# First full version of the recommender kernel: gathered embeddings, pipelined attention MLP, softmax pooling, batch norm and FFN on hand-placed semaphores

A Trainium2 kernel in raw Bass, reviewed for correctness before it was run.

## The reference

~~~python
import numpy as np
import jax
import jax.numpy as jnp
def _softmax(x, axis=-1):
    return jax.nn.softmax(x, axis=axis)
def _gelu(x):
    return jax.nn.gelu(x, approximate=True)
def _silu(x):
    return jax.nn.silu(x)
def _sigmoid(x):
    return jax.nn.sigmoid(x)
def _layernorm(x, axis=-1, eps=1e-05):
    m = jnp.mean(x, axis=axis, keepdims=True)
    v = jnp.var(x, axis=axis, keepdims=True)
    return (x - m) / jnp.sqrt(v + eps)
def _scatter_add(tgt, idx, src, axis=0):
    return tgt.at[idx].add(src)
def _segment_sum(src, seg, n):
    return jax.ops.segment_sum(src, seg, n)
kernel_name = 'mk_rec_standalone_d1_rec_r8_d6fe87'
def setup_inputs(seed: int=0):
    np.random.seed(seed)
    _w = jnp.asarray
    def _rec_inputs():
        import jax
        import jax.numpy as jnp
        _rk = jax.random.key(seed)
        r_dense_inputs = -0.00608245 + 1.00131 * jax.random.normal(jax.random.fold_in(_rk, 1), (2048, 8), jnp.float32)
        r_sparse_inputs = jnp.stack([jax.random.randint(jax.random.fold_in(jax.random.fold_in(_rk, 2), 0), (2048,), 20, 99981, jnp.int32), jax.random.randint(jax.random.fold_in(jax.random.fold_in(_rk, 2), 1), (2048,), 8, 12498, jnp.int32), jax.random.randint(jax.random.fold_in(jax.random.fold_in(_rk, 2), 2), (2048,), 23, 99994, jnp.int32)], axis=1)
        r_seq_inputs = jax.random.randint(jax.random.fold_in(_rk, 3), (2048, 40, 2), 0, 12500, jnp.int32)
        r_item_inputs = jnp.stack([jax.random.randint(jax.random.fold_in(jax.random.fold_in(_rk, 4), 0), (2048,), 9, 99996, jnp.int32), jax.random.randint(jax.random.fold_in(jax.random.fold_in(_rk, 4), 1), (2048,), 15, 99995, jnp.int32)], axis=1)
        return (r_dense_inputs, r_sparse_inputs, r_seq_inputs, r_item_inputs)
    r_dense_inputs, r_sparse_inputs, r_seq_inputs, r_item_inputs = _rec_inputs()
    def _L0_rec_setup():
        import jax, jax.numpy as jnp
        import numpy as np
        B, L, NB = (1024, 40, 2)
        V, E = (12500, 64)
        NS, ND = (3, 8)
        D = NB * E
        ALL = D + D + (ND + NS * E)
        NEG_INF = -2.0 ** 32 + 1
        BN_EPS = 0.001
        def prelu(x, alpha):
            return jnp.where(x > 0, x, alpha * x)
        key = jax.random.key(seed)
        ks = jax.random.split(key, 20)
        inp = {'dense_inputs': jax.random.normal(ks[0], (B, ND), jnp.float32), 'sparse_inputs': jax.random.randint(ks[1], (B, NS), 0, V), 'seq_inputs': jax.random.randint(ks[2], (B, L, NB), 0, V), 'item_inputs': jax.random.randint(ks[3], (B, NB), 0, V), 'emb_sparse': jax.random.uniform(ks[4], (NS, V, E), jnp.float32, -0.05, 0.05), 'emb_seq': jax.random.uniform(ks[5], (NB, V, E), jnp.float32, -0.05, 0.05), 'att_W1': jax.random.normal(ks[6], (4 * D, 80), jnp.float32) * 0.05, 'att_b1': jnp.zeros((80,), jnp.float32), 'att_W2': jax.random.normal(ks[7], (80, 40), jnp.float32) * 0.05, 'att_b2': jnp.zeros((40,), jnp.float32), 'att_Wf': jax.random.normal(ks[8], (40, 1), jnp.float32) * 0.05, 'att_bf': jnp.zeros((1,), jnp.float32), 'bn_gamma': jnp.ones((ALL,), jnp.float32), 'bn_beta': jnp.zeros((ALL,), jnp.float32), 'bn_mean': jnp.zeros((ALL,), jnp.float32), 'bn_var': jnp.ones((ALL,), jnp.float32), 'ffn_W1': jax.random.normal(ks[9], (ALL, 80), jnp.float32) * 0.05, 'ffn_b1': jnp.zeros((80,), jnp.float32), 'ffn_a1': jnp.full((80,), 0.25, jnp.float32), 'ffn_W2': jax.random.normal(ks[10], (80, 40), jnp.float32) * 0.05, 'ffn_b2': jnp.zeros((40,), jnp.float32), 'ffn_a2': jnp.full((40,), 0.25, jnp.float32), 'out_W': jax.random.normal(ks[11], (40, 1), jnp.float32) * 0.05, 'out_b': jnp.zeros((1,), jnp.float32)}
        return inp
    _L0_rec_all = _L0_rec_setup()
    _L0_rec_in = {k: v for k, v in _L0_rec_all.items() if k in ('emb_sparse', 'emb_seq', 'att_W1', 'att_b1', 'att_W2', 'att_b2', 'att_Wf', 'att_bf', 'bn_gamma', 'bn_beta', 'bn_mean', 'bn_var', 'ffn_W1', 'ffn_b1', 'ffn_a1', 'ffn_W2', 'ffn_b2', 'ffn_a2', 'out_W', 'out_b')}
    del _L0_rec_all
    return {'r_dense_inputs': r_dense_inputs, 'r_sparse_inputs': r_sparse_inputs, 'r_seq_inputs': r_seq_inputs, 'r_item_inputs': r_item_inputs, 'L0_rec_emb_sparse': _L0_rec_in['emb_sparse'], 'L0_rec_emb_seq': _L0_rec_in['emb_seq'], 'L0_rec_att_W1': _L0_rec_in['att_W1'], 'L0_rec_att_b1': _L0_rec_in['att_b1'], 'L0_rec_att_W2': _L0_rec_in['att_W2'], 'L0_rec_att_b2': _L0_rec_in['att_b2'], 'L0_rec_att_Wf': _L0_rec_in['att_Wf'], 'L0_rec_att_bf': _L0_rec_in['att_bf'], 'L0_rec_bn_gamma': _L0_rec_in['bn_gamma'], 'L0_rec_bn_beta': _L0_rec_in['bn_beta'], 'L0_rec_bn_mean': _L0_rec_in['bn_mean'], 'L0_rec_bn_var': _L0_rec_in['bn_var'], 'L0_rec_ffn_W1': _L0_rec_in['ffn_W1'], 'L0_rec_ffn_b1': _L0_rec_in['ffn_b1'], 'L0_rec_ffn_a1': _L0_rec_in['ffn_a1'], 'L0_rec_ffn_W2': _L0_rec_in['ffn_W2'], 'L0_rec_ffn_b2': _L0_rec_in['ffn_b2'], 'L0_rec_ffn_a2': _L0_rec_in['ffn_a2'], 'L0_rec_out_W': _L0_rec_in['out_W'], 'L0_rec_out_b': _L0_rec_in['out_b']}
def reference(r_dense_inputs, r_sparse_inputs, r_seq_inputs, r_item_inputs, L0_rec_emb_sparse, L0_rec_emb_seq, L0_rec_att_W1, L0_rec_att_b1, L0_rec_att_W2, L0_rec_att_b2, L0_rec_att_Wf, L0_rec_att_bf, L0_rec_bn_gamma, L0_rec_bn_beta, L0_rec_bn_mean, L0_rec_bn_var, L0_rec_ffn_W1, L0_rec_ffn_b1, L0_rec_ffn_a1, L0_rec_ffn_W2, L0_rec_ffn_b2, L0_rec_ffn_a2, L0_rec_out_W, L0_rec_out_b):
    import jax
    import jax.numpy as jnp
    def _L0_rec_ref(dense_inputs, sparse_inputs, seq_inputs, item_inputs, emb_sparse, emb_seq, att_W1, att_b1, att_W2, att_b2, att_Wf, att_bf, bn_gamma, bn_beta, bn_mean, bn_var, ffn_W1, ffn_b1, ffn_a1, ffn_W2, ffn_b2, ffn_a2, out_W, out_b):
        import jax, jax.numpy as jnp
        import numpy as np
        B, L, NB = (1024, 40, 2)
        V, E = (12500, 64)
        NS, ND = (3, 8)
        D = NB * E
        ALL = D + D + (ND + NS * E)
        NEG_INF = -2.0 ** 32 + 1
        BN_EPS = 0.001
        def prelu(x, alpha):
            return jnp.where(x > 0, x, alpha * x)
        mask = seq_inputs[:, :, 0] != 0
        other_info = jnp.concatenate([dense_inputs] + [emb_sparse[i][sparse_inputs[:, i]] for i in range(NS)], axis=-1)
        seq_embed = jnp.concatenate([emb_seq[i][seq_inputs[:, :, i]] for i in range(NB)], axis=-1)
        item_embed = jnp.concatenate([emb_seq[i][item_inputs[:, i]] for i in range(NB)], axis=-1)
        q = jnp.broadcast_to(item_embed[:, None, :], seq_embed.shape)
        info = jnp.concatenate([q, seq_embed, q - seq_embed, q * seq_embed], axis=-1)
        h = jax.nn.sigmoid(info @ att_W1 + att_b1)
        h = jax.nn.sigmoid(h @ att_W2 + att_b2)
        logits = (h @ att_Wf + att_bf)[..., 0]
        logits = jnp.where(mask, logits, NEG_INF)
        att = jax.nn.softmax(logits, axis=-1)
        user_info = jnp.einsum('bl,bld->bd', att, seq_embed)
        info_all = jnp.concatenate([user_info, item_embed, other_info], axis=-1)
        info_all = bn_gamma * (info_all - bn_mean) * jax.lax.rsqrt(bn_var + BN_EPS) + bn_beta
        info_all = prelu(info_all @ ffn_W1 + ffn_b1, ffn_a1)
        info_all = prelu(info_all @ ffn_W2 + ffn_b2, ffn_a2)
        return jax.nn.sigmoid(info_all @ out_W + out_b)
    y = _L0_rec_ref(r_dense_inputs, r_sparse_inputs, r_seq_inputs, r_item_inputs, L0_rec_emb_sparse, L0_rec_emb_seq, L0_rec_att_W1, L0_rec_att_b1, L0_rec_att_W2, L0_rec_att_b2, L0_rec_att_Wf, L0_rec_att_bf, L0_rec_bn_gamma, L0_rec_bn_beta, L0_rec_bn_mean, L0_rec_bn_var, L0_rec_ffn_W1, L0_rec_ffn_b1, L0_rec_ffn_a1, L0_rec_ffn_W2, L0_rec_ffn_b2, L0_rec_ffn_a2, L0_rec_out_W, L0_rec_out_b)
    return y
_drawn_inputs = setup_inputs
def setup_inputs(seed=0):
    import zlib
    import numpy as np
    out = dict(_drawn_inputs(seed))
    spreads = {'L0_rec_att_b1': (0.0, 2.0),
     'L0_rec_att_b2': (0.0, 2.0),
     'L0_rec_bn_gamma': (1.0, 0.6),
     'L0_rec_bn_beta': (0.0, 0.8),
     'L0_rec_bn_mean': (0.0, 0.8),
     'L0_rec_bn_var': (1.0, 0.6),
     'L0_rec_ffn_b1': (0.0, 2.0),
     'L0_rec_ffn_a1': (0.25, 0.6),
     'L0_rec_ffn_b2': (0.0, 2.0),
     'L0_rec_ffn_a2': (0.25, 0.6)}
    factors = {'r_dense_inputs': 8.0,
     'L0_rec_emb_sparse': 8.0,
     'L0_rec_emb_seq': 8.0,
     'L0_rec_att_W1': 64.0,
     'L0_rec_att_W2': 64.0,
     'L0_rec_att_Wf': 64.0,
     'L0_rec_ffn_W1': 8.0,
     'L0_rec_ffn_W2': 6.857}
    for name, (base, spread) in spreads.items():
        noise = np.random.default_rng([zlib.crc32(name.encode()), seed]).standard_normal(out[name].shape)
        drawn = base * np.exp(spread * noise) if base else spread * noise
        out[name] = jnp.asarray(drawn.astype(out[name].dtype))
    for name, factor in factors.items():
        out[name] = (out[name] * factor).astype(out[name].dtype)
    return out
~~~

## The kernel

A first version; none has passed the check yet.

The kernel scores 2048 rows in 16 tiles of 128. It gathers history, item and sparse embeddings with indirect DMAs into two half-buffers, so that the next tile's gathers run under the current tile's compute. The attention MLP runs transposed in ten groups of four steps, with the item part of layer 1 computed once per tile and added afterwards. The softmax-weighted history sum runs on the vector engine, batch norm is folded into one scale and shift per feature, and the FFN finishes each tile. All ordering is by explicit counting semaphores inside per-engine loops.

~~~python
from contextlib import ExitStack
import concourse.bass as bass
from concourse import mybir
F32 = mybir.dt.float32
I32 = mybir.dt.int32
ALU = mybir.AluOpType
ACT = mybir.ActivationFunctionType
AX = mybir.AxisListType
P = 128
MASKED = -2.0 ** 32 + 1
BN_EPS = 0.001
def build(nc, dense, sparse, seq, item, emb_sparse, emb_seq, att_w1, att_b1, att_w2, att_b2, att_wf, att_bf,
          bn_gamma, bn_beta, bn_mean, bn_var, ffn_w1, ffn_b1, ffn_a1, ffn_w2, ffn_b2, ffn_a2, out_w, out_b, out):
    ROWS, L, NB = seq.shape
    V, E = emb_seq.shape[1:]
    NS, ND = sparse.shape[1], dense.shape[1]
    D = NB * E
    A1, A2 = att_w2.shape
    H1, H2 = ffn_w2.shape
    TILES = ROWS // P
    PAIRS = TILES // 2
    G = 4
    GROUPS = L // G
    N = G * P
    SEQ, NI = L * NB, L * NB + NB
    NX = NI + NS
    UP = 64
    assert D == P and A2 <= UP and GROUPS == 10 and TILES % 2 == 0
    seq_table = emb_seq.rearrange("n v e -> (n v) e")
    sparse_table = emb_sparse.rearrange("n v e -> (n v) e")
    USER, ITEM, DENSE = (0, D), (D, D), (2 * D, ND)
    SPARSE_A, SPARSE_B = (2 * D + ND, 2 * E), (2 * D + ND + 2 * E, (NS - 2) * E)
    CHUNKS = [USER, ITEM, DENSE, SPARSE_A, SPARSE_B]
    ctx = ExitStack()
    with ctx:
        def sb(name, shape, dt=F32):
            return ctx.enter_context(nc.sbuf_tensor(name, shape, dt))
        def ps(name):
            return ctx.enter_context(nc.psum_tensor(name, [P, 512], F32))
        def sem(name):
            return ctx.enter_context(nc.semaphore(name))
        raw = sb("raw", [P, TILES + 1, NX], I32)
        wrap = sb("wrap", [P, NX])
        table_start = sb("table_start", [P, NX])
        idx = [sb(f"idx{h}", [P, NX], I32) for h in range(2)]
        masked = [sb(f"masked{h}", [P, L], I32) for h in range(2)]
        masked_logit = sb("masked_logit", [P, L])
        hist = sb("hist", [P, 2, L * D])
        items = sb("items", [P, 2, D])
        sparse_rows = sb("sparse_rows", [P, 2, NS * E])
        dense_rows = sb("dense_rows", [P, TILES, ND])
        dense_now = sb("dense_now", [P, ND])
        ident = sb("ident", [P, P])
        w1_raw = sb("w1_raw", [P, 4, A1])
        w1_item = sb("w1_item", [P, A1])
        w1_hist = sb("w1_hist", [P, A1])
        w1_prod = w1_raw[:, 3, :]
        b1 = sb("b1", [A1, 1])
        w2 = sb("w2", [A1, UP])
        b2 = sb("b2", [P, 1])
        wf = sb("wf", [P, 2])
        bf = sb("bf", [P, 1])
        fw1 = sb("fw1", [P, len(CHUNKS), H1])
        fb1 = sb("fb1", [H1, 1])
        fa1 = sb("fa1", [H1, 1])
        fw2 = sb("fw2", [H1, H2])
        fb2 = sb("fb2", [H2, 1])
        fa2 = sb("fa2", [H2, 1])
        ow = sb("ow", [H2, 1])
        ob = sb("ob", [1, 1])
        bn = sb("bn", [P, 4, len(CHUNKS)])
        bn_x = sb("bn_x", [P, 3, len(CHUNKS)])
        std = sb("std", [P, len(CHUNKS)])
        eps = sb("eps", [P, 1])
        bn_scale = sb("bn_scale", [P, len(CHUNKS)])
        bn_shift = sb("bn_shift", [P, len(CHUNKS)])
        hist_t = sb("hist_t", [P, 2, N])
        prod_t = sb("prod_t", [P, 2, N])
        hidden1 = sb("hidden1", [A1, 2, N])
        hidden2 = sb("hidden2", [P, N // 2])
        item_t = sb("item_t", [P, P])
        item_part = sb("item_part", [A1, P])
        logit = sb("logit", [P, L])
        neg_max = sb("neg_max", [P, 1])
        weight = sb("weight", [P, L])
        total = sb("total", [P, 1])
        inv_total = sb("inv_total", [P, 1])
        odd_sum = sb("odd_sum", [P, D])
        user = sb("user", [P, D])
        x = sb("x", [P, len(CHUNKS), P])
        z1 = sb("z1", [H1, P])
        n1 = sb("n1", [H1, P])
        y1 = sb("y1", [H1, P])
        z2 = sb("z2", [H2, P])
        n2 = sb("n2", [H2, P])
        y2 = sb("y2", [H2, P])
        score = sb("score", [1, ROWS])
        turned = [ps(f"turned{s}") for s in range(2)]
        pre1 = [ps(f"pre1{s}") for s in range(2)]
        pre2 = ps("pre2")
        logits = ps("logits")
        small = ps("small")
        sums = ps("sums")
        even_acc, odd_acc = sums[:, 0:D], sums[:, D:2 * D]
        idx_loaded = sem("idx_loaded")
        idx_rest_loaded = sem("idx_rest_loaded")
        att_weights_loaded = sem("att_weights_loaded")
        ffn_weights_loaded = sem("ffn_weights_loaded")
        stored = sem("stored")
        padded = sem("padded")
        dense_ready = sem("dense_ready")
        ident_zeroed = sem("ident_zeroed")
        ident_ready = sem("ident_ready")
        w1_ready = sem("w1_ready")
        bn_step = sem("bn_step")
        bn_ready = sem("bn_ready")
        std_ready = sem("std_ready")
        idx_ready = sem("idx_ready")
        idx_step = sem("idx_step")
        items_landed = [sem(f"items_landed{h}") for h in range(2)]
        sparse_landed = [sem(f"sparse_landed{h}") for h in range(2)]
        group_landed = [sem(f"group_landed{s}") for s in range(2)]
        group_ready = sem("group_ready")
        tile_consumed = sem("tile_consumed")
        group_turned = sem("group_turned")
        group_copied = sem("group_copied")
        product_ready = sem("product_ready")
        layer1_done = sem("layer1_done")
        item_added = sem("item_added")
        hidden1_ready = sem("hidden1_ready")
        layer2_done = sem("layer2_done")
        hidden2_ready = sem("hidden2_ready")
        item_turned = sem("item_turned")
        item_copied = sem("item_copied")
        item_part_done = sem("item_part_done")
        item_part_ready = sem("item_part_ready")
        logits_done = sem("logits_done")
        softmax_step = sem("softmax_step")
        max_ready = sem("max_ready")
        weights_ready = sem("weights_ready")
        sum_step = sem("sum_step")
        user_step = sem("user_step")
        user_ready = sem("user_ready")
        side_turned = sem("side_turned")
        side_copied = sem("side_copied")
        user_turned = sem("user_turned")
        user_copied = sem("user_copied")
        ffn1_done = sem("ffn1_done")
        z1_ready = sem("z1_ready")
        n1_ready = sem("n1_ready")
        y1_ready = sem("y1_ready")
        ffn2_done = sem("ffn2_done")
        z2_ready = sem("z2_ready")
        n2_ready = sem("n2_ready")
        y2_ready = sem("y2_ready")
        score_done = sem("score_done")
        score_ready = sem("score_ready")
        def wait(eng, semaphore, count):
            eng.wait_ge(semaphore, count)
            eng.nop(nofuse=True)
        block = ctx.enter_context(nc.Block())
        @block.sync
        def _(sp):
            seq_t = seq.rearrange("(t p) l n -> p t (l n)", p=P)
            item_tiles = item.rearrange("(t p) n -> p t n", p=P)
            sparse_tiles = sparse.rearrange("(t p) n -> p t n", p=P)
            with nc.allow_non_contiguous_dma(reason="short index rows and vectors by partition"):
                sp.dma_start(raw[:, 0, 0:SEQ], seq_t[:, 0, :]).then_inc(idx_loaded, 16)
                sp.dma_start(raw[:, 0, SEQ:NI], item_tiles[:, 0, :]).then_inc(idx_loaded, 16)
                sp.dma_start(raw[:, 0, NI:NX], sparse_tiles[:, 0, :]).then_inc(idx_loaded, 16)
                sp.dma_start(w1_raw[:, :, :], att_w1.rearrange("(c p) n -> p c n", p=P)).then_inc(att_weights_loaded, 16)
                sp.dma_start(b1[:, :], att_b1.rearrange("(p o) -> p o", o=1)).then_inc(att_weights_loaded, 16)
                sp.wait_ge(padded, 1)
                sp.dma_start(w2[:, 0:A2], att_w2).then_inc(att_weights_loaded, 16)
                for half in range(2):
                    rows = slice(UP * half, UP * half + A2)
                    sp.dma_start(b2[rows, :], att_b2.rearrange("(p o) -> p o", o=1)).then_inc(att_weights_loaded, 16)
                    sp.dma_start(wf[rows, half:half + 1], att_wf).then_inc(att_weights_loaded, 16)
                sp.dma_start(bf[:, :], att_bf.rearrange("(p o) -> p o", o=1).broadcast_to([P, 1]))\
                    .then_inc(att_weights_loaded, 16)
                sp.dma_start(raw[:, 1:TILES, 0:SEQ], seq_t[:, 1:TILES, :]).then_inc(idx_rest_loaded, 16)
                sp.dma_start(raw[:, 1:TILES, SEQ:NI], item_tiles[:, 1:TILES, :]).then_inc(idx_rest_loaded, 16)
                sp.dma_start(raw[:, 1:TILES, NI:NX], sparse_tiles[:, 1:TILES, :]).then_inc(idx_rest_loaded, 16)
                sp.dma_start(dense_rows[:, :, :], dense.rearrange("(t p) n -> p t n", p=P)).then_inc(ffn_weights_loaded, 16)
                for c, (first, k) in enumerate(CHUNKS):
                    sp.dma_start(fw1[0:k, c, :], ffn_w1[first:first + k, :]).then_inc(ffn_weights_loaded, 16)
                    for v, vector in enumerate((bn_gamma, bn_beta, bn_mean, bn_var)):
                        sp.dma_start(bn[0:k, v, c:c + 1], vector[first:first + k].rearrange("(p o) -> p o", o=1))\
                            .then_inc(ffn_weights_loaded, 16)
                for tile, vector in ((fb1, ffn_b1), (fa1, ffn_a1), (fb2, ffn_b2), (fa2, ffn_a2), (ob, out_b)):
                    sp.dma_start(tile[:, :], vector.rearrange("(p o) -> p o", o=1)).then_inc(ffn_weights_loaded, 16)
                sp.dma_start(fw2[:, :], ffn_w2).then_inc(ffn_weights_loaded, 16)
                sp.dma_start(ow[:, :], out_w).then_inc(ffn_weights_loaded, 16)
            sp.wait_ge(score_ready, TILES)
            sp.dma_start(out.rearrange("r o -> o r"), score[:, :]).then_inc(stored, 16)
            sp.wait_ge(stored, 16)
        ATT_LOADS = 16 * 8
        FFN_LOADS = 16 * (1 + 5 * len(CHUNKS) + 7)
        @block.gpsimd
        def _(gp):
            gp.memset(ident[:, :], 0.0).then_inc(ident_zeroed, 1)
            gp.wait_ge(ident_zeroed, 1)
            gp.affine_select(out=ident[:, :], in_=ident[:, :], compare_op=ALU.not_equal, fill=1.0, base=0,
                             pattern=[[-1, P]], channel_multiplier=1).then_inc(ident_ready, 1)
            def gather(rows, table, index, landed):
                gp.indirect_dma_start(rows, None, table, bass.IndirectOffsetOnAxis(ap=index, axis=0)).then_inc(landed, 16)
            with gp.Fori(0, PAIRS) as pair:
                for half in range(2):
                    tile = pair * 2 + half
                    wait(gp, idx_ready, tile + 1)
                    wait(gp, tile_consumed, tile + 1)
                    for n in range(NB):
                        gather(items[:, half, n * E:(n + 1) * E], seq_table, idx[half][:, SEQ + n:SEQ + n + 1],
                               items_landed[half])
                    for g in range(GROUPS):
                        for k in range(G * NB):
                            if g > 0 and k == 6:
                                gp.wait_ge(group_landed[(g - 1) % 2], 16 * G * NB * (tile * (GROUPS // 2) + (g - 1) // 2 + 1))
                                gp.nop(nofuse=True).then_inc(group_ready, 1)
                            c = g * G * NB + k
                            gather(hist[:, half, c * E:(c + 1) * E], seq_table, idx[half][:, c:c + 1], group_landed[g % 2])
                    for n in range(NS):
                        gather(sparse_rows[:, half, n * E:(n + 1) * E], sparse_table, idx[half][:, NI + n:NI + n + 1],
                               sparse_landed[half])
                    gp.wait_ge(group_landed[(GROUPS - 1) % 2], 16 * G * NB * (tile + 1) * (GROUPS // 2))
                    gp.nop(nofuse=True).then_inc(group_ready, 1)
        @block.tensor
        def _(pe):
            pe.sem_inc(tile_consumed, 2)
            pe.wait_ge(ident_ready, 1)
            pe.wait_ge(att_weights_loaded, ATT_LOADS)
            pe.wait_ge(w1_ready, 1)
            with pe.Fori(0, PAIRS) as pair:
                for half in range(2):
                    tile = pair * 2 + half
                    base = tile * GROUPS
                    def turn_group(g):
                        pe.wait_ge(group_ready, base + (g + 1))
                        for j in range(G):
                            step = g * G + j
                            last = nc.tensor.transpose(turned[g % 2][:, j * P:(j + 1) * P],
                                                       hist[:, half, step * D:(step + 1) * D], ident[:, :])
                        last.then_inc(group_turned, 1)
                    def layer1(g):
                        pe.wait_ge(group_copied, base + (g + 1))
                        nc.tensor.matmul(pre1[g % 2][0:A1, :], w1_hist[:, :], hist_t[:, g % 2, :], start=True, stop=False)
                        pe.wait_ge(product_ready, base + (g + 1))
                        nc.tensor.matmul(pre1[g % 2][0:A1, :], w1_prod, prod_t[:, g % 2, :], start=False, stop=True)\
                            .then_inc(layer1_done, 1)
                    def layer2(g):
                        pe.wait_ge(hidden1_ready, base + (g + 1))
                        for k in range(2):
                            last = nc.tensor.matmul(pre2[UP * k:UP * (k + 1), 0:N // 2], w2[:, :],
                                                    hidden1[:, g % 2, k * N // 2:(k + 1) * N // 2], start=True, stop=True)
                        last.then_inc(layer2_done, 1)
                    def logits_of(g):
                        pe.wait_ge(hidden2_ready, base + (g + 1))
                        for j in range(2):
                            last = nc.tensor.matmul(logits[:, g * G + 2 * j:g * G + 2 * j + 2],
                                                    hidden2[:, j * P:(j + 1) * P], wf[:, :], start=True, stop=True)
                        return last
                    pe.wait_ge(items_landed[half], 16 * NB * (pair + 1))
                    nc.tensor.transpose(small[:, 0:P], items[:, half, :], ident[:, :]).then_inc(item_turned, 1)
                    pe.wait_ge(item_copied, tile + 1)
                    nc.tensor.matmul(small[0:A1, P:2 * P], w1_item[:, :], item_t[:, :], start=True, stop=True)\
                        .then_inc(item_part_done, 1)
                    turn_group(0)
                    for g in range(GROUPS):
                        if g + 1 < GROUPS:
                            turn_group(g + 1)
                        layer1(g)
                        if g >= 2:
                            logits_of(g - 2)
                        if g >= 1:
                            layer2(g - 1)
                    logits_of(GROUPS - 2)
                    layer2(GROUPS - 1)
                    logits_of(GROUPS - 1).then_inc(logits_done, 1)
                    pe.wait_ge(ffn_weights_loaded, FFN_LOADS)
                    pe.wait_ge(item_part_ready, tile + 1)
                    pe.wait_ge(sparse_landed[half], 16 * NS * (pair + 1))
                    nc.tensor.transpose(small[:, 0:P], sparse_rows[:, half, 0:2 * E], ident[:, :])
                    nc.tensor.transpose(small[0:SPARSE_B[1], P:2 * P], sparse_rows[:, half, 2 * E:NS * E], ident[:, :])
                    pe.wait_ge(dense_ready, tile + 1)
                    nc.tensor.transpose(small[0:ND, 2 * P:3 * P], dense_now[:, :], ident[:, :])\
                        .then_inc(side_turned, 1)
                    pe.wait_ge(side_copied, tile + 1)
                    pe.wait_ge(user_ready, tile + 1)
                    nc.tensor.transpose(small[:, 3 * P:4 * P], user[:, :], ident[:, :]).then_inc(user_turned, 1)
                    pe.wait_ge(user_copied, tile + 1)
                    pe.sem_inc(tile_consumed, 1)
                    for c, (_, k) in enumerate(CHUNKS):
                        last = nc.tensor.matmul(small[0:H1, 0:P], fw1[0:k, c, :], x[0:k, c, :], start=(c == 0),
                                                stop=(c == len(CHUNKS) - 1))
                    last.then_inc(ffn1_done, 1)
                    pe.wait_ge(y1_ready, tile + 1)
                    nc.tensor.matmul(small[0:H2, 0:P], fw2[:, :], y1[:, :], start=True, stop=True).then_inc(ffn2_done, 1)
                    pe.wait_ge(y2_ready, tile + 1)
                    nc.tensor.matmul(small[0:1, 0:P], ow[:, :], y2[:, :], start=True, stop=True).then_inc(score_done, 1)
                    pe.wait_ge(score_ready, tile + 1)
        @block.scalar
        def _(act):
            act.wait_ge(ffn_weights_loaded, FFN_LOADS)
            act.wait_ge(padded, 1)
            nc.scalar.activation(std[:, :], bn[:, 3, :], ACT.Sqrt, bias=eps[:, :]).then_inc(std_ready, 1)
            act.wait_ge(bn_ready, 1)
            def normalised(c, region):
                k = CHUNKS[c][1]
                return nc.scalar.activation(x[0:k, c, :], region, ACT.Identity, scale=bn_scale[0:k, c:c + 1],
                                            bias=bn_shift[0:k, c:c + 1])
            with act.Fori(0, PAIRS) as pair:
                for half in range(2):
                    tile = pair * 2 + half
                    base = tile * GROUPS
                    def copy_group(g, slot):
                        act.wait_ge(group_turned, base + (g + 1))
                        nc.scalar.copy(hist_t[:, slot, :], turned[slot][:, :]).then_inc(group_copied, 1)
                    def sigmoid1(g, slot):
                        act.wait_ge(item_added, base + (g + 1))
                        nc.scalar.activation(hidden1[:, slot, :], pre1[slot][0:A1, :], ACT.Sigmoid).then_inc(hidden1_ready, 1)
                    def sigmoid2(g):
                        act.wait_ge(layer2_done, base + (g + 1))
                        nc.scalar.activation(hidden2[:, :], pre2[:, 0:N // 2], ACT.Sigmoid, bias=b2[:, :])\
                            .then_inc(hidden2_ready, 1)
                    act.wait_ge(item_turned, tile + 1)
                    nc.scalar.copy(item_t[:, :], small[:, 0:P]).then_inc(item_copied, 1)
                    normalised(1, small[:, 0:P])
                    act.wait_ge(item_part_done, tile + 1)
                    nc.scalar.activation(item_part[:, :], small[0:A1, P:2 * P], ACT.Identity, bias=b1[:, :])\
                        .then_inc(item_part_ready, 1)
                    copy_group(0, 0)
                    copy_group(1, 1)
                    sigmoid1(0, 0)
                    copy_group(2, 0)
                    sigmoid1(1, 1)
                    with act.Fori(0, (GROUPS - 4) // 2) as step:
                        for s in range(2):
                            g = step * 2 + (2 + s)
                            sigmoid2(g - 2)
                            copy_group(g + 1, 1 - s)
                            sigmoid1(g, s)
                    sigmoid2(GROUPS - 4)
                    copy_group(GROUPS - 1, 1)
                    sigmoid1(GROUPS - 2, 0)
                    sigmoid2(GROUPS - 3)
                    sigmoid1(GROUPS - 1, 1)
                    sigmoid2(GROUPS - 2)
                    sigmoid2(GROUPS - 1)
                    act.wait_ge(max_ready, tile + 1)
                    nc.scalar.activation(weight[:, :], logit[:, :], ACT.Exp, bias=neg_max[:, :], accum_out=total[:, :])\
                        .then_inc(weights_ready, 1)
                    act.wait_ge(side_turned, tile + 1)
                    normalised(3, small[:, 0:P])
                    normalised(4, small[0:SPARSE_B[1], P:2 * P])
                    normalised(2, small[0:ND, 2 * P:3 * P]).then_inc(side_copied, 1)
                    act.wait_ge(user_turned, tile + 1)
                    normalised(0, small[:, 3 * P:4 * P]).then_inc(user_copied, 1)
                    act.wait_ge(ffn1_done, tile + 1)
                    nc.scalar.activation(z1[:, :], small[0:H1, 0:P], ACT.Identity, bias=fb1[:, :]).then_inc(z1_ready, 1)
                    act.wait_ge(ffn2_done, tile + 1)
                    nc.scalar.activation(z2[:, :], small[0:H2, 0:P], ACT.Identity, bias=fb2[:, :]).then_inc(z2_ready, 1)
                    wait(act, score_done, tile + 1)
                    nc.scalar.activation(score[:, bass.ds(tile * P, P)], small[0:1, 0:P], ACT.Sigmoid, bias=ob[:, :])\
                        .then_inc(score_ready, 1)
        @block.vector
        def _(dve):
            nc.vector.memset(w2[:, :], 0.0)
            nc.vector.memset(b2[:, :], 0.0)
            nc.vector.memset(wf[:, :], 0.0)
            nc.vector.memset(bn[:, :, :], 1.0)
            nc.vector.memset(raw[:, TILES, :], 0)
            nc.vector.memset(masked_logit[:, :], MASKED)
            nc.vector.memset(eps[:, :], BN_EPS)
            for n in range(NB):
                nc.vector.memset(table_start[:, n:NI:NB], float(n * V))
            for n in range(NS):
                last = nc.vector.memset(table_start[:, NI + n:NI + n + 1], float(n * V))
            last.then_inc(padded, 1)
            dve.wait_ge(padded, 1)
            def row_numbers(tile, half):
                before = tile * 3
                nc.vector.tensor_scalar(wrap[:, :], raw[:, tile, :], 0.0, float(V), ALU.is_lt, ALU.mult).then_inc(idx_step, 1)
                dve.wait_ge(idx_step, before + 1)
                nc.vector.tensor_tensor(wrap[:, :], wrap[:, :], raw[:, tile, :], ALU.add).then_inc(idx_step, 1)
                dve.wait_ge(idx_step, before + 2)
                nc.vector.tensor_scalar(wrap[:, :], wrap[:, :], 0.0, float(V - 1), ALU.max, ALU.min).then_inc(idx_step, 1)
                dve.wait_ge(idx_step, before + 3)
                nc.vector.tensor_tensor(idx[half][:, :], wrap[:, :], table_start[:, :], ALU.add).then_inc(idx_ready, 1)
                nc.vector.tensor_scalar(masked[half][:, :].rearrange("p (g j k) -> p g j k", j=2, k=2),
                                        raw[:, tile, 0:SEQ:NB].rearrange("p (g k j) -> p g j k", k=2, j=2),
                                        0.0, None, ALU.is_equal)
            dve.wait_ge(idx_loaded, 48)
            row_numbers(0, 0)
            dve.wait_ge(att_weights_loaded, ATT_LOADS)
            nc.vector.tensor_tensor(w1_item[:, :], w1_raw[:, 0, :], w1_raw[:, 2, :], ALU.add)
            nc.vector.tensor_tensor(w1_hist[:, :], w1_raw[:, 1, :], w1_raw[:, 2, :], ALU.subtract).then_inc(w1_ready, 1)
            v, r, t = (bn_x[:, i, :] for i in range(3))
            steps = [0]
            def settled(instruction):
                steps[0] += 1
                instruction.then_inc(bn_step, 1)
                dve.wait_ge(bn_step, steps[0])
            dve.wait_ge(ffn_weights_loaded, FFN_LOADS)
            settled(nc.vector.tensor_scalar(v, bn[:, 3, :], BN_EPS, None, ALU.add))
            dve.wait_ge(std_ready, 1)
            settled(nc.vector.reciprocal(r, std[:, :]))
            settled(nc.vector.tensor_tensor(t, r, r, ALU.mult))
            settled(nc.vector.tensor_tensor(t, t, v, ALU.mult))
            settled(nc.vector.tensor_scalar(t, t, -0.5, 1.5, ALU.mult, ALU.add))
            settled(nc.vector.tensor_tensor(r, r, t, ALU.mult))
            settled(nc.vector.tensor_tensor(bn_scale[:, :], bn[:, 0, :], r, ALU.mult))
            settled(nc.vector.tensor_tensor(t, bn[:, 2, :], bn_scale[:, :], ALU.mult))
            nc.vector.tensor_tensor(bn_shift[:, :], bn[:, 1, :], t, ALU.subtract).then_inc(bn_ready, 1)
            dve.wait_ge(idx_rest_loaded, 48)
            with dve.Fori(0, PAIRS) as pair:
                for half in range(2):
                    tile = pair * 2 + half
                    base = tile * GROUPS
                    def product(g, slot):
                        dve.wait_ge(group_copied, base + (g + 1))
                        nc.vector.tensor_tensor(prod_t[:, slot, :].rearrange("p (l b) -> p l b", b=P),
                                                turned[slot][:, :].rearrange("p (l b) -> p l b", b=P),
                                                item_t[:, :].unsqueeze(1).broadcast_to([P, G, P]), ALU.mult)\
                            .then_inc(product_ready, 1)
                    def add_item(g, slot):
                        dve.wait_ge(layer1_done, base + (g + 1))
                        columns = pre1[slot][0:A1, :].rearrange("p (l b) -> p l b", b=P)
                        nc.vector.tensor_tensor(columns, columns, item_part[:, :].unsqueeze(1).broadcast_to([A1, G, P]),
                                                ALU.add).then_inc(item_added, 1)
                    row_numbers(tile + 1, 1 - half)
                    nc.vector.tensor_copy(dense_now[:, :], dense_rows[:, tile, :]).then_inc(dense_ready, 1)
                    wait(dve, item_copied, tile + 1)
                    product(0, 0)
                    product(1, 1)
                    wait(dve, item_part_ready, tile + 1)
                    add_item(0, 0)
                    product(2, 0)
                    add_item(1, 1)
                    with dve.Fori(0, (GROUPS - 4) // 2) as step:
                        for s in range(2):
                            g = step * 2 + (2 + s)
                            product(g + 1, 1 - s)
                            add_item(g, s)
                    product(GROUPS - 1, 1)
                    add_item(GROUPS - 2, 0)
                    add_item(GROUPS - 1, 1)
                    dve.wait_ge(logits_done, tile + 1)
                    nc.vector.tensor_scalar(logit[:, :], logits[:, 0:L], bf[:, :], None, ALU.add).then_inc(softmax_step, 1)
                    dve.wait_ge(softmax_step, tile * 2 + 1)
                    nc.vector.copy_predicated(logit[:, :], masked[half][:, :], masked_logit[:, :]).then_inc(softmax_step, 1)
                    dve.wait_ge(softmax_step, tile * 2 + 2)
                    nc.vector.tensor_reduce(neg_max[:, :], logit[:, :], AX.X, ALU.max, negate=True).then_inc(max_ready, 1)
                    wait(dve, weights_ready, tile + 1)
                    nc.vector.reciprocal(inv_total[:, :], total[:, :])
                    before = tile * L
                    def add_step(g, k):
                        row = hist[:, half, bass.ds((g * G + k) * D, D)]
                        by = weight[:, bass.ds(g * G + (k // 2 + 2 * (k % 2)), 1)]
                        acc = odd_acc if k % 2 else even_acc
                        if isinstance(g, int) and g == 0 and k < 2:
                            nc.vector.tensor_scalar(acc, row, by, None, ALU.mult).then_inc(sum_step, 1)
                        else:
                            dve.wait_ge(sum_step, before + (g * G + (k - 1)))
                            nc.vector.scalar_tensor_tensor(acc, row, by, acc, ALU.mult, ALU.add).then_inc(sum_step, 1)
                    for k in range(G):
                        add_step(0, k)
                    with dve.Fori(1, GROUPS) as g:
                        for k in range(G):
                            add_step(g, k)
                    dve.wait_ge(sum_step, before + L)
                    nc.vector.tensor_scalar(odd_sum[:, :], odd_acc, inv_total[:, :], None, ALU.mult).then_inc(user_step, 1)
                    dve.wait_ge(user_step, tile + 1)
                    nc.vector.scalar_tensor_tensor(user[:, :], even_acc, inv_total[:, :], odd_sum[:, :], ALU.mult, ALU.add)\
                        .then_inc(user_ready, 1)
                    dve.wait_ge(z1_ready, tile + 1)
                    nc.vector.tensor_scalar(n1[:, :], z1[:, :], 0.0, fa1[:, :], ALU.min, ALU.mult).then_inc(n1_ready, 1)
                    dve.wait_ge(n1_ready, tile + 1)
                    nc.vector.scalar_tensor_tensor(y1[:, :], z1[:, :], 0.0, n1[:, :], ALU.max, ALU.add).then_inc(y1_ready, 1)
                    dve.wait_ge(z2_ready, tile + 1)
                    nc.vector.tensor_scalar(n2[:, :], z2[:, :], 0.0, fa2[:, :], ALU.min, ALU.mult).then_inc(n2_ready, 1)
                    dve.wait_ge(n2_ready, tile + 1)
                    nc.vector.scalar_tensor_tensor(y2[:, :], z2[:, :], 0.0, n2[:, :], ALU.max, ALU.add).then_inc(y2_ready, 1)
INPUTS = ["r_dense_inputs", "r_sparse_inputs", "r_seq_inputs", "r_item_inputs", "L0_rec_emb_sparse", "L0_rec_emb_seq",
          "L0_rec_att_W1", "L0_rec_att_b1", "L0_rec_att_W2", "L0_rec_att_b2", "L0_rec_att_Wf", "L0_rec_att_bf",
          "L0_rec_bn_gamma", "L0_rec_bn_beta", "L0_rec_bn_mean", "L0_rec_bn_var", "L0_rec_ffn_W1", "L0_rec_ffn_b1",
          "L0_rec_ffn_a1", "L0_rec_ffn_W2", "L0_rec_ffn_b2", "L0_rec_ffn_a2", "L0_rec_out_W", "L0_rec_out_b"]
def kernel(**inputs):
    import numpy as _np
    import concourse.bacc as _bacc
    from concourse import mybir as _mybir
    from concourse.bass_utils import run_bass_kernel_spmd as _run
    nc = _bacc.Bacc("TRN2", target_bir_lowering=False, num_devices=1)
    arrays, args = {}, []
    for name in INPUTS:
        a = _np.ascontiguousarray(inputs[name])
        arrays[f"in_{name}_dram"] = a
        args.append(nc.dram_tensor(f"in_{name}_dram", a.shape, _mybir.dt.from_np(a.dtype), kind="ExternalInput").ap())
    rows = inputs["r_dense_inputs"].shape[0]
    args.append(nc.dram_tensor("out_0_dram", (rows, 1), _mybir.dt.float32, kind="ExternalOutput").ap())
    build(nc, *args)
    r = _run(nc, [arrays], core_ids=[0])
    return r.results[0]["out_0_dram"]
~~~

## The check

The check is the build for the chip, then a run in the instruction-level simulator with its race detector on. The run must end, and the outputs must be finite and agree with the reference within bounds. The ways it can end:

A. it passes
B. a data race: two accesses to the same memory (SBUF, PSUM or DRAM) that nothing orders, a PSUM bank conflict among them
C. a semaphore race: a wait that different increments can meet, or an increment or clear that is not ordered with a wait and can change what the wait sees
D. deadlock or hang: instructions wait on each other for ever, whether the build finds the cycle, the simulator stops, or the run times out
E. NaN or inf turns up in an output or on the way
F. wrong values: finite, but they differ from the reference by more than the check allows
G. a read of memory that was never written or still holds another tile's data, or an access out of bounds
H. the build refuses the kernel: no space, an operand or instruction that the hardware rules do not allow, or a check of the builder such as low-precision accumulation
I. the chip stops the program with an error

## The review, before the run

**Load counts.** `ATT_LOADS` is 16*8: w1, b1, w2, two b2, two wf, bf. `FFN_LOADS` is 16*(1+25+7) = 528, for 33 DMAs. Both waits ask for the full total, so no partial DMA count can satisfy them. `padded` orders the fills before the w2, b2, wf and bn loads.

**Gathers.** Each group adds 8*16 = 128 to `group_landed[g % 2]`. The wait at `k == 6` of group g covers group g-1, before group g+1 is issued on that semaphore. `group_ready` rises 9+1 = 10 per tile, matching `base = tile * GROUPS`. Reuse of `hist[half]` waits on `tile_consumed`. That starts at 2 and rises after `user_ready` and `user_copied`, so the transposes and the vector sums are finished.

**Indices.** Wrap, clamp to V-1 and add the table start; the maximum of 37499 is exact in fp32. Tile 16 reads the zeroed `raw[:, TILES, :]` and is never gathered. `idx[1-half]` is rewritten only after the FFN of the tile that used it.

**Group pipeline.**
- `turned`: ACT reads, then DVE reads after `group_copied`. PE rewrites it for g+2 only after `layer1(g)` waited on `product_ready`.
- `pre1`: PE, DVE, ACT in turn. `layer2(g)` waits on `hidden1_ready` before `layer1(g+2)`.
- `pre2` and `hidden2`: `logits_of(g)` precedes `layer2(g+1)`.
- The ACT and DVE inner loops cover g = 2..7 and the tails finish 8 and 9. Walking the three engines through groups 0 to 9 finds no cycle of waits.

**Layouts.** Logit column 4g+2j+k holds step 4g+2k+j. The `masked` rearrange and `k // 2 + 2 * (k % 2)` both agree. Padding rows of `hidden2` meet zero rows of `wf`. W0+W2, W1-W2 and W3 are the right split. The five FFN chunks sum to 456.

**Vector sums.** Step s waits for s-1 completions, so step s-2 on the same accumulator is done. Only DVE touches the `sums` bank, and each instruction takes one PSUM tensor input.

**Numerics.** The Sqrt receives a Newton correction, and softmax subtracts the maximum. Nothing looks uninitialised.

**Least trusted: the `small` bank at the start of each tile.** ACT runs `nc.scalar.copy(item_t[:, :], small[:, 0:P]).then_inc(item_copied, 1)` and then `normalised(1, small[:, 0:P])`. The second instruction reads the same bank again and signals nothing itself.

PE waits only for `item_copied` and then issues `nc.tensor.matmul(small[0:A1, P:2 * P], w1_item[:, :], item_t[:, :], ...)`. That wait is met when the copy ends, so the second ACT read and the PE write are both free to run. ACT reads partitions 0-127 and PE writes partitions 0-79, so quadrants 0, 1 and 2 of one bank are shared. Columns 0-127 and 128-255 are disjoint, but the Trainium skill's PSUM page says a collision goes by bank and 32-partition quadrant, even for disjoint columns.

The later `item_part_done` wait comes after `normalised(1)` on ACT and does not hold PE back. The overlap is likely in time as well: a 128-column ACT read with two pointer operands lasts a few hundred nanoseconds, and PE is released at its start. It recurs on all 16 tiles.

The rest of the `small` sequence is serialised. `item_part_ready`, `side_copied`, `user_copied`, `y1_ready`, `y2_ready` and `score_ready` each cover the last ACT read before PE writes. `side_copied` is awaited although the user transpose uses fresh columns, so the code elsewhere treats the bank as one resource. Putting the `item_copied` increment on `normalised(1)` would close the gap.

**Smaller doubts.** `weight[:, bass.ds(...)]` is a per-partition scalar at a register offset, which the builder might refuse. `layer2` writes 64 output partitions at start 64 with K = 80, which fits column tiling.

Chances: A 22%, B 60%, C 3%, D 3%, E 1%, F 3%, G 2%, H 5%, I 1%.

Forecast: B

## The result

The version failed with a data race.

~~~text
PsumBankConflict: PSUM bank conflict (core 0): PE WRITE(small) and the earlier Activation READ(small) both use PSUM bank 6, partitions 0-31, and nothing orders them: the earlier instruction is Activation instruction #3 and engine PE is only synchronized with Activation instructions through #2. Two engines may not access one 2048-byte PSUM bank within the same 32-partition quadrant at the same time, reads included and whether or not their bytes overlap (here partitions 0-127 on Activation and 0-79 on PE): the bank is one single-ported RAM per partition and the hardware does not arbitrate. On trn2 the NEFF runs to completion and NRT reports TRAINIUM_NC_ERROR_TYPE_PSUM_COLLISION (NRT_EXEC_COMPLETED_WITH_ERR, code 1004), a colliding read can return corrupted data and a colliding Activation or DVE write is mostly dropped; measured for every pairing of a PE write, an Activation read or write and a DVE read or write in one block, clean across quadrants and across banks. Order the two with a semaphore wait, or put them on different banks. (neuron-cc's scheduler fences such pairs, in a pass concourse does not run; Tile serializes the accesses to each PSUM bank.)
Prior Instruction I-1171 : ACT Activation out=[dt.float32@x_set+128:[[640, 128], [1, 128]]] in=[dt.float32@small_set:[[512, 128], [1, 128]], dt.float32@bn_shift_set+1:[[5, 128], [1, 1]], dt.float32@bn_scale_set+1:[[5, 128], [1, 1]], 0] func=ActivationFunctionType.Identity 
Current Instruction I-755 :  PE Matmult wait:S[item_copied]>=R[PE_tmp_752] out=[dt.float32@small_set+128:[[512, 80], [1, 128]]] in=[dt.float32@item_t_set:[[128, 128], [1, 128]], dt.float32@w1_item_set:[[80, 128], [1, 80]]] start_tensor_calc=True stop_tensor_calc=True tile_size=(128, 128) tile_position=(0, 0)  update:S[item_part_done]++1
~~~

## The repair

A later version passed the same check. Against the failing version:

~~~diff
--- before.py
+++ after.py
@@ -295,7 +295,7 @@
                     last.then_inc(ffn1_done, 1)
                     pe.wait_ge(y1_ready, tile + 1)
                     nc.tensor.matmul(small[0:H2, 0:P], fw2[:, :], y1[:, :], start=True, stop=True).then_inc(ffn2_done, 1)
-                    pe.wait_ge(y2_ready, tile + 1)
+                    wait(pe, y2_ready, tile + 1)
                     nc.tensor.matmul(small[0:1, 0:P], ow[:, :], y2[:, :], start=True, stop=True).then_inc(score_done, 1)
                     pe.wait_ge(score_ready, tile + 1)
         @block.scalar
@@ -323,8 +323,8 @@
                         nc.scalar.activation(hidden2[:, :], pre2[:, 0:N // 2], ACT.Sigmoid, bias=b2[:, :])\
                             .then_inc(hidden2_ready, 1)
                     act.wait_ge(item_turned, tile + 1)
+                    normalised(1, small[:, 0:P])
                     nc.scalar.copy(item_t[:, :], small[:, 0:P]).then_inc(item_copied, 1)
-                    normalised(1, small[:, 0:P])
                     act.wait_ge(item_part_done, tile + 1)
                     nc.scalar.activation(item_part[:, :], small[0:A1, P:2 * P], ACT.Identity, bias=b1[:, :])\
                         .then_inc(item_part_ready, 1)
@@ -446,7 +446,7 @@
                     add_item(GROUPS - 1, 1)
                     dve.wait_ge(logits_done, tile + 1)
                     nc.vector.tensor_scalar(logit[:, :], logits[:, 0:L], bf[:, :], None, ALU.add).then_inc(softmax_step, 1)
-                    dve.wait_ge(softmax_step, tile * 2 + 1)
+                    wait(dve, softmax_step, tile * 2 + 1)
                     nc.vector.copy_predicated(logit[:, :], masked[half][:, :], masked_logit[:, :]).then_inc(softmax_step, 1)
                     dve.wait_ge(softmax_step, tile * 2 + 2)
                     nc.vector.tensor_reduce(neg_max[:, :], logit[:, :], AX.X, ALU.max, negate=True).then_inc(max_ready, 1)
~~~

## Which parts matter

Each of these was run through the same check:

- only the part of the repair at lines 298 to 298 (from `pe.wait_ge(y2_ready, tile + 1)`) of the failing version: failed with a data race, as before
- only the part of the repair at lines 326 to 327 (from `nc.scalar.copy(item_t[:, :], small[:, 0:P]).then_inc(item_copied, 1)`) of the failing version: passed the check
- only the part of the repair at lines 449 to 449 (from `dve.wait_ge(softmax_step, tile * 2 + 1)`) of the failing version: failed with a data race, as before

## Why

**The fault.** At the start of each tile the scalar engine reads one region of the bank `small` twice, and announces only the first read:

- `nc.scalar.copy(item_t[:, :], small[:, 0:P]).then_inc(item_copied, 1)`
- `normalised(1, small[:, 0:P])`, which expands to an Identity activation into `x[0:k, 1, :]` and increments nothing.

The tensor engine then runs `pe.wait_ge(item_copied, tile + 1)` and issues `nc.tensor.matmul(small[0:A1, P:2 * P], w1_item[:, :], item_t[:, :], start=True, stop=True)`. The wait is met by the end of the copy. From that moment the second activation and the matmul are both free to run.

The next wait on the scalar side is `act.wait_ge(item_part_done, tile + 1)`. It stands after `normalised(1, ...)` and makes later scalar work wait for the matmul. It does nothing to hold the matmul back until the second read has finished.

**How the message follows.** The two accesses share no bytes: the activation reads columns 0-127 and the matmul writes columns 128-255. The conflict is by bank and 32-partition quadrant. The read covers partitions 0-127 and the write covers 0-79, so quadrants 0, 1 and 2 are shared, and the tool names partitions 0-31. In allocation order, counting from 0, `turned` takes 0 and 1, `pre1` 2 and 3, `pre2` 4 and `logits` 5, so `small` is number 6, the bank in the message.

Counting scalar compute instructions from 1, the `Sqrt` before the loop is #1, the first trip's copy is #2 and its `normalised(1, ...)` is #3. That agrees with "Activation instruction #3" and "only synchronized with Activation instructions through #2". On that count the report is from half 0 of the first pair. The same lines recur in every tile.

**The repair.** The deciding part swaps the two scalar lines, so that `normalised(1, ...)` comes first and the copy, still carrying `item_copied`, comes last. The increment now follows both reads in the scalar engine's in-order stream, so the existing wait on the tensor engine covers both. Run alone, this part passed the check.

It cures the fault and does not merely silence the check. The matmul is now held until the last scalar read of the bank before it in the tile has been announced. The increment also stays on the instruction that produces `item_t`, which both the matmul and the vector engine's `product` read after waiting on `item_copied`.

**The other two parts.** One replaces `pe.wait_ge(y2_ready, tile + 1)`, the other `dve.wait_ge(softmax_step, tile * 2 + 1)`. Both put the `wait` helper there, which adds a `nop` after the wait. Neither touches the scalar pair. Each alone still failed with a data race, as before, and the swap passes without them. They have nothing to do with this fault.

**Not settled.** What the two added `nop`s are for is not shown by any run. Moving the `item_copied` increment onto `normalised(1, ...)`, as the review proposed, is not run.

## On a chip

Yes, it could do harm on a chip: the Trainium skill's PSUM page reports that a TensorE write and a ScalarE read in one bank and quadrant at the same time end the run with status 1004 and can return wrong data to the read, even with disjoint columns. Here the read at risk fills the item chunk of `x`. The tool message says the same; no chip run of this kernel is shown, so whether the two overlap in time on every tile is not known.

## The review in hindsight

The review chose B and named the exact pair the tool reported. The deciding step was asking, for the bank `small`, which scalar read is the last before the tensor engine writes, and finding that `item_copied` sits on the copy while `normalised(1, small[:, 0:P])` "reads the same bank again and signals nothing itself". It then checked the conflict by bank and quadrant instead of by columns. It also closed the obvious escape by noting that the `item_part_done` wait comes after the second read.

The remaining uses of `small` were called serialised, and the run with only the swap passed, which agrees.

The proposed fix differs from the one used. Moving the increment to `normalised(1)` should also order the bank by the same in-order argument, though it was not run, but readers of `item_t` would then rely on a semaphore attached to a later instruction than the one producing it. Swapping the lines keeps the increment on the producer and covers both reads.

## What to carry to other kernels

When one engine reads a PSUM bank several times before another engine writes it, check that the increment the writer waits on covers the last of those reads, not merely the read that produced the writer's operand. Judge the conflict by bank and 32-partition quadrant: disjoint columns do not help. A later wait by the reader on the writer's result orders the wrong direction. Where an in-order engine has one read that signals and one that does not, check whether the signalling read is issued last; here the swap alone passed the check.
